# A change to a kernel

A Trainium2 kernel in raw Bass for eight cores. Each change is traced through the code before it is run; then its result is given, and at the end why.

## The inputs

From the reference program:

~~~python
kernel_name = 'mk_seq_postln_d1_jaxref_1024_720e92'
def setup_inputs(seed: int = 0):
    np.random.seed(seed)
    _w = jnp.asarray
    def _L0_attn_setup():
        import jax, jax.numpy as jnp
        import numpy as np
        EPS_LAM = 1e-08
        LN_EPS = 1e-05
        def _linear_recurrence(lam, values):
            B, T, D = values.shape
            a = jnp.broadcast_to(lam[None, None, :], (B, T, D))
            def combine(e1, e2):
                a1, b1 = e1
                a2, b2 = e2
                return (a1 * a2, a2 * b1 + b2)
            _, h = jax.lax.associative_scan(combine, (a, values), axis=1)
            return h
        key = jax.random.key(seed)
        ks = jax.random.split(key, 8)
        B, T, D = (8, 8192, 1024)
        x = jax.random.normal(ks[0], (B, T, D), dtype=jnp.float32)
        log_lambda_raw = jax.random.normal(ks[1], (D,), dtype=jnp.float32) * 0.5 - 1.0
        Wb = jax.random.normal(ks[2], (D, D), dtype=jnp.float32) / np.sqrt(D)
        bb = jnp.zeros((D,), dtype=jnp.float32)
        Wc = jax.random.normal(ks[3], (D, D), dtype=jnp.float32) / np.sqrt(D)
        bc = jnp.zeros((D,), dtype=jnp.float32)
        gamma = jnp.ones((D,), dtype=jnp.float32)
        beta = jnp.zeros((D,), dtype=jnp.float32)
        return {'x': x, 'log_lambda_raw': log_lambda_raw, 'Wb': Wb, 'bb': bb, 'Wc': Wc, 'bc': bc, 'gamma': gamma, 'beta': beta}
    _L0_attn_in = _L0_attn_setup()
    def _L0_ffn_setup():
        import jax, jax.numpy as jnp
        import numpy as np
        INT8_MAX = 127.0
        def _absmax_scale(x, axes):
            amax = jnp.max(jnp.abs(x), axis=axes, keepdims=True)
            return jnp.maximum(amax, 1e-12) / INT8_MAX
        key = jax.random.key(seed)
        k1, k2 = jax.random.split(key)
        lhs = jax.random.normal(k1, (4, 8192, 1024), dtype=jnp.float32)
        rhs = jax.random.normal(k2, (1024, 1024), dtype=jnp.float32)
        return {'lhs': lhs, 'rhs': rhs}
    _L0_ffn_in = _L0_ffn_setup()
    _d = {
        "L0_attn_x": _L0_attn_in["x"],
        "L0_attn_log_lambda_raw": _L0_attn_in["log_lambda_raw"],
        "L0_attn_Wb": _L0_attn_in["Wb"],
        "L0_attn_bb": _L0_attn_in["bb"],
        "L0_attn_Wc": _L0_attn_in["Wc"],
        "L0_attn_bc": _L0_attn_in["bc"],
        "L0_attn_gamma": _L0_attn_in["gamma"],
        "L0_attn_beta": _L0_attn_in["beta"],
        "L0_ffn_rhs": _L0_ffn_in["rhs"],
    }
    _x0 = _d["L0_attn_x"]
    _d["L0_attn_x"] = jax.random.normal(jax.random.fold_in(jax.random.key(seed), 1), (8, 8192, 1024), dtype=_x0.dtype)
    del _x0
    return _d
~~~

## The kernel

This version passes the check below. Parts that the changes do not touch are left out, as marked.

~~~python
import contextlib
import numpy as np
import concourse.bass as bass
import concourse.mybir as mybir
from concourse.bass_utils import run_bass_kernel_spmd
F32 = mybir.dt.float32
BF16 = mybir.dt.bfloat16
AF = mybir.ActivationFunctionType
OP = mybir.AluOpType
AX = mybir.AxisListType
C23 = 12582912.0
C52 = 6755399441055744.0
LN_EPS = 1e-5
D = 1024
NDT = D // 128
CT = 256
def build_nc(T=8192):
    NT = T // 128
    NCH = T // CT
    NH = 2 * NCH
    nc = bass.Bass("TRN2", target_bir_lowering=False)
# ... lines 22 to 28 stand in the diff
    bcd = nc.dram_tensor("bc", [D], F32, kind="ExternalInput")
    gad = nc.dram_tensor("gamma", [D], F32, kind="ExternalInput")
    bed = nc.dram_tensor("beta", [D], F32, kind="ExternalInput")
    yd = nc.dram_tensor("y", [T, D], F32, kind="ExternalOutput")
    with contextlib.ExitStack() as stk:
        E = stk.enter_context
        def sbt(name, shape, dt=F32):
            return E(nc.sbuf_tensor(name, shape, dt))
        def sems(names):
            return [E(nc.semaphore(n)) for n in names.split()]
        wbh = sbt("wbh", [128, NDT * D], BF16)
        wbl = sbt("wbl", [128, NDT * D], BF16)
# ... lines 41 to 48 stand in the diff
        xh = sbt("xh", [128, NDT * CT], BF16)
        xl = sbt("xl", [128, NDT * CT], BF16)
        gS = sbt("gS", [128, NDT * CT])
        car = sbt("car", [128, NDT])
# ... lines 53 to 57 left out
        qT = [sbt(f"qT{i}", [128, D], BF16) for i in range(2)]
        junk = sbt("junk", [128, D], BF16)
        idf = sbt("idf", [128, 128])
        small = sbt("small", [128, 64])
        stats = [sbt(f"stats{p}", [128, 32]) for p in range(4)]
        def pl(i, n=1):
            return pool[:, i * D:(i + n) * D]
        X = [pl(0), pl(1)]
        Z = [pl(2), pl(3), pl(4), pl(5)]
# ... lines 67 to 72 stand in the diff
            return G[:, half * 4:half * 4 + 4, tile * 128:tile * 128 + 128]
        def blocks(t):
            return t.rearrange("p (k t) -> p k t", k=4)
# ... lines 76 to 82 stand in the diff
            return w[:].rearrange("p (m k f) -> p m k f", m=7, k=4)[:, m0:m1, k, :]
        def col(o, w=1):
# ... lines 85 to 91 stand in the diff
        def sc(i, nm):
            o = SCI[nm]
            return stats[i % 4][:, o:o + 1]
        ps1 = [E(nc.psum_tensor(f"psa{i}", [128, 512], F32)) for i in range(3)]
        ps2 = [E(nc.psum_tensor(f"psb{i}", [128, 512], F32)) for i in range(3)]
        ps3 = [E(nc.psum_tensor(f"psc{i}", [128, 512], F32)) for i in range(2)]
        ld_lam, ld_bb, ld_g, ld_be, ld_bc = sems("ld_lam ld_bb ld_g ld_be ld_bc")
        ld_wb = sems("ld_wb0 ld_wb1 ld_wb2 ld_wb3 ld_wb4")
        ld_wc = sems("ld_wc0 ld_wc1 ld_wc2 ld_wc3")
        ld_r = sems("ld_r0 ld_r1 ld_r2 ld_r3 ld_r4 ld_r5 ld_r6 ld_r7")
        ld_xT = sems("ld_xT0 ld_xT1")
# ... lines 103 to 113 stand in the diff
        p_m3, v_t3, v_r2, v_s3, a_s3, a_nm3, a_y = sems("p_m3 v_t3 v_r2 v_s3 a_s3 a_nm3 a_y")
        def quarter(w, n, k0=0, k1=NDT):
# ... lines 116 to 118 left out
        with nc.Block() as blk:
            @blk.sync
            def _(e):
                def load_xT(m):
                    if m >= 2:
                        e.wait_ge(a_xh, m - 1)
                        e.wait_ge(g_xl, m - 1)
                    e.dma_start(XT[m % 2][:], xTd.ap()[m]).then_inc(ld_xT[m % 2], 16)
# ... lines 127 to 145 stand in the diff
                        wc_gone(2 + (j - 1) // 2)
                    elif j >= 5:
                        e.wait_ge(a_rq, j - 4)
# ... lines 149 to 156 stand in the diff
                                          qT[j % 2][:]).then_inc(ld_rT[j % 2], 16)
                def turn_q(i):
                    if i >= 2:
                        e.wait_ge(p_m3, 2 * (i - 2) + 2)
                    else:
                        e.wait_ge(ld_rT[i], 64)
                    e.wait_ge(v_q, i + 1)
                    e.dma_start_transpose(qT[i % 2][:].rearrange("p (k f) -> p k f", k=NDT),
                                          qb[i % 2][:]).then_inc(ld_qT[i % 2], 16)
                def store_y(i):
                    e.wait_ge(a_y, i + 1)
                    e.dma_start(bass.AP(yd, i * 128 * D, [[D, 128], [1, D]]), Z[i % 4]).then_inc(st_y[i % 4], 16)
                load_xT(0)
                e.dma_start(ST[0][:, 0:1024], wbTd.ap()[0, :, 0:1024]).then_inc(ld_wb[0], 16)
                e.dma_start(ST[0][:, 1024:2048], wbTd.ap()[0, :, 1024:2048]).then_inc(ld_wb[4], 16)
                load_xT(1)
                for n in range(1, 4):
# ... lines 174 to 219 stand in the diff
                    e.wait_ge(st_y[r], 16 * (NT // 4))
            @blk.gpsimd
            def _(e):
# ... lines 223 to 226 left out
                def x_lo(m):
                    c, h = m // 2, m % 2
                    e.wait_ge(a_xh, m + 1)
                    if c >= 2:
                        e.wait_ge(p_m1, 4 * c)
                    hi, lo = (ah, al) if c == 0 else (xh, xl)
                    e.tensor_tensor(lo[:, h * 1024:(h + 1) * 1024], XT[m % 2][:],
                                    hi[:, h * 1024:(h + 1) * 1024], OP.subtract).then_inc(g_xl, 1)
# ... lines 235 to 285 stand in the diff
                    if c + 2 < NCH:
                        x_lo(2 * c + 4)
                    g_lo(c + 1, 3)
                    g_lo(c + 1, 4)
                    if c + 2 < NCH:
# ... lines 291 to 298 stand in the diff
                    n = 4 * c + g
                    b = n % 3
# ... lines 301 to 305 left out
                    idx = 0
                    for t, (wt, xt) in enumerate(((wbh, hi), (wbl, hi), (wbh, lo))):
# ... lines 308 to 314 left out
                        for kk in range(NDT):
# ... lines 316 to 319 left out
                            for jo in range(2):
                                j = 2 * g + jo
                                ins = e.matmul(ps1[b][:, jo * CT:(jo + 1) * CT],
                                               wt[:, kk * D + j * 128: kk * D + (j + 1) * 128],
                                               xt[:, kk * CT:(kk + 1) * CT],
# ... lines 325 to 354 stand in the diff
                                          csc[:, j:j + 1].broadcast_to([128, 128]), idf[:])
                    ins.then_inc(p_cs, 1)
                def prod(c, r):
# ... lines 358 to 360 left out
                    e.wait_ge(a_ph, 7 * c + r + 1)
                    idx = 0
                    for t, (gt, wt) in enumerate(((ah, wsh), (ah, wsl), (al, wsh))):
# ... lines 364 to 369 stand in the diff
                                           stop=(idx == 11), skip_group_check=True)
                            idx += 1
# ... lines 372 to 378 stand in the diff
                        e.wait_ge(v_scan, 8 * NCH)
                    elif i == NT - 1:
# ... lines 381 to 384 left out
                    for kk in range(NDT):
                        ins = e.matmul(ps[h][:], qT[i % 2][:, kk * 128:(kk + 1) * 128],
                                       qrs[:, kk * D + h * 512: kk * D + (h + 1) * 512],
                                       start=(kk == 0), stop=(kk == NDT - 1))
                    ins.then_inc(p_m3, 1)
                for g in range(4):
# ... lines 391 to 403 stand in the diff
                    prod(c, 6)
                    if c + 2 < NCH:
                        mm1(c + 2, 0)
                        mm1(c + 2, 1)
# ... lines 408 to 418 stand in the diff
            def _(e):
                def w_lo(n):
# ... lines 421 to 447 stand in the diff
                                    apply_absolute_value=True).then_inc(v_mx, 1)
                    e.wait_ge(v_mx, j + 1)
                    e.tensor_scalar(csc[:, j:j + 1], csc[:, j:j + 1], 1e-12, i127, OP.max, OP.mult).then_inc(v_cs, 1)
                    e.wait_ge(v_cs, 2 * j + 1)
# ... lines 452 to 455 left out
                def scan(n):
                    c, g = n // 4, n % 4
                    e.wait_ge(p_m1, n + 1)
# ... lines 459 to 465 stand in the diff
                                             lamc[:, j:j + 1].broadcast_to([128, CT]),
# ... lines 467 to 482 stand in the diff
                    e.wait_ge(a_ph, 7 * c + 3)
                    e.wait_ge(g_pl, 7 * c + 3)
                    e.tensor_tensor(gq(0, 1), gq(0, 1), blocks(Sb[1][:]), OP.subtract).then_inc(v_S, 1)
                def evac(c, n):
                    r, bank, tile, half = ((0, 0, 0, 0), (1, 1, 1, 1), (2, 2, 0, 0), (3, 0, 0, 1), (4, 1, 0, 1),
                                           (5, 0, 1, 0), (5, 0, 1, 1), (6, 2, 1, 0))[n]
                    i = 2 * c + tile
                    e.wait_ge(p_m2, 7 * c + r + 1)
                    zh = Z[i % 4][:, half * 512:(half + 1) * 512]
                    if n in (0, 1, 3, 5):
                        e.wait_ge(g_xc, i + 1)
                        e.tensor_tensor(zh, ps2[bank][:], zh, OP.add).then_inc(v_z, 1)
                    else:
                        e.wait_ge(v_z, 8 * c + (0, 0, 1, 0, 4, 0, 2, 6)[n])
                        e.scalar_tensor_tensor(zh, ps2[bank][:], 1.0, zh, OP.mult, OP.add,
                                               accum_out=sc(i, f"szn{half}")).then_inc(v_z, 1)
# ... lines 499 to 501 left out
                def norm1_t(i):
                    if i == 0:
                        e.wait_ge(a_rq, 4)
                    e.wait_ge(v_z, 8 * (i // 2) + (8 if i % 2 else 5))
                    e.tensor_scalar(sc(i, "mu1"), sc(i, "szn0"), sc(i, "szn1"), -1.0 / D,
                                    OP.add, OP.mult).then_inc(v_s1, 1)
# ... lines 508 to 514 stand in the diff
                    e.wait_ge(g_xb, i + 1)
                    e.scalar_tensor_tensor(Z[i % 4], Tb, sc(i, "rs1"), X[i % 2], OP.mult, OP.add,
                                           accum_out=sc(i, "sr1")).then_inc(v_r1, 1)
                    e.wait_ge(v_r1, i + 1)
                    e.tensor_scalar(sc(i, "mu2"), sc(i, "sr1"), -1.0 / D, None, OP.mult).then_inc(v_s2, 1)
                    mean_bias(sc(i, "mu2"), sc(i, "be2"), v_s2, 2 * i + 1)
                def absmax(i):
                    e.wait_ge(a_n2, i + 1)
                    e.tensor_reduce(sc(i, "am"), Z[i % 4], AX.X, OP.max, apply_absolute_value=True).then_inc(v_am, 1)
                    e.wait_ge(v_am, 3 * i + 1)
                    e.tensor_scalar(sc(i, "sro"), sc(i, "am"), 1e-12, i127, OP.max, OP.mult).then_inc(v_am, 1)
                    e.wait_ge(v_am, 3 * i + 2)
                    e.reciprocal(sc(i, "ivs"), sc(i, "sro")).then_inc(v_am, 1)
                def q_round(i):
                    e.wait_ge(a_A, i + 1)
                    if i >= 2:
                        e.wait_ge(ld_qT[i % 2], 16 * (i // 2))
                    e.tensor_scalar(qb[i % 2][:], Aq, cxc, None, OP.subtract).then_inc(v_q, 1)
                def mm3_evac(i, ps=ps3):
                    for h in range(2):
# ... lines 535 to 541 stand in the diff
                    e.wait_ge(a_A, i + 1)
                    e.scalar_tensor_tensor(Z[i % 4], Tb, 1.0, Z[i % 4], OP.mult, OP.add,
                                           accum_out=sc(i, "sr2")).then_inc(v_r2, 1)
# ... lines 545 to 572 left out
                e.wait_ge(v_om, 3)
                e.wait_ge(ld_bb, 16)
                e.tensor_tensor(bbc, bbc, ics, OP.mult).then_inc(v_om, 1)
# ... lines 576 to 622 stand in the diff
                rhs_clip(1)
# ... lines 624 to 647 left out
                scan(8)
# ... lines 649 to 666 stand in the diff
                    evac(c, 3)
# ... lines 668 to 672 left out
                    evac(c, 5)
# ... lines 674 to 702 stand in the diff
                mm3_evac(NT - 2, ps1)
                mm3_evac(NT - 1)
            @blk.scalar
            def _(e):
# ... lines 707 to 713 left out
                def w_hi(n):
                    if n == 0:
                        for k0 in (0, 4):
                            e.wait_ge(ld_wb[k0], 16)
                            e.copy(quarter(wbh, 0, k0, k0 + 4), stq(0, k0, k0 + 4)).then_inc(a_wh, 1)
# ... lines 719 to 745 stand in the diff
                def rhs_A(j):
                    e.wait_ge(v_cs, 2 * j + 2)
# ... lines 748 to 756 stand in the diff
                    sq, be, va, rs = (sc(i, x + t) for x in ("sq", "be", "va", "rs"))
# ... lines 758 to 766 left out
                def norm2(i):
# ... lines 768 to 773 left out
                    e.activation(Z[i % 4], Z[i % 4], AF.Identity, bias=sc(i, "nm2"),
                                 scale=sc(i, "rs2")).then_inc(a_n2, 1)
                def scale_q(i):
                    e.wait_ge(a_n2, i + 1)
                    e.wait_ge(v_am, 3 * i + 3)
                    if i:
                        e.wait_ge(v_q, i)
                    else:
                        e.wait_ge(a_rq, 5)
                    e.activation(Aq, Z[i % 4], AF.Identity, bias=cxc, scale=sc(i, "ivs")).then_inc(a_A, 1)
                def norm3(i):
                    e.wait_ge(v_r2, i + 1)
                    e.activation(junk[:], Z[i % 4], AF.Square, accum_out=sc(i, "sq3")).then_inc(a_s3, 1)
                    rstd(i, "3", v_s3, a_s3)
                    e.wait_ge(a_s3, 3 * i + 3)
                    e.activation(sc(i, "nm3"), sc(i, "mu3"), AF.Copy, scale=sc(i, "rs3")).then_inc(a_nm3, 1)
                    e.wait_ge(a_nm3, i + 1)
                    e.activation(Z[i % 4], Z[i % 4], AF.Identity, bias=sc(i, "nm3"),
                                 scale=sc(i, "rs3")).then_inc(a_y, 1)
# ... lines 793 to 800 left out
                w_hi(2)
# ... lines 802 to 820 stand in the diff
                rhs_q(0)
# ... lines 822 to 840 left out
                rhs_A(7)
# ... lines 842 to 857 stand in the diff
                    g_hi(c + 1, 5)
                    scale_q(a)
# ... lines 860 to 876 stand in the diff
    B, T, _ = L0_attn_x.shape
    nc = build_nc(T=T)
    nc.finalize()
    def quarters(w):
        return np.ascontiguousarray(np.asarray(w).T.reshape(NDT, 128, 4, 256).transpose(2, 1, 0, 3)).reshape(4, 128, -1)
# ... lines 882 to 890 stand in the diff
        "bc": np.ascontiguousarray(np.asarray(L0_attn_bc)),
# ... lines 892 to 899 left out
~~~

## The check

Each version is built for the chip and then run in the instruction-level simulator with its race detector on. The run must end, and the outputs must be finite and agree with the reference within bounds. A version can fail by a data race, a semaphore race, a deadlock, NaN or inf, wrong values, a read of memory that it has not written, or a refusal by the build. The simulator fills memory that was never written with NaN and refuses most reads of bytes that still belong to an earlier tile.

## Change 1, to the kernel above

~~~diff
--- before.py
+++ after.py
@@ -22,7 +22,7 @@
     xd = nc.dram_tensor("x", [T, D], F32, kind="ExternalInput")
     xTd = nc.dram_tensor("xT", [NH, 128, 4 * CT], F32, kind="ExternalInput")
     wbTd = nc.dram_tensor("wbT", [4, 128, NDT * 256], F32, kind="ExternalInput")
-    wcTd = nc.dram_tensor("wcT", [D, D], F32, kind="ExternalInput")
+    wcTd = nc.dram_tensor("wcT", [4, 128, 2 * D], F32, kind="ExternalInput")
     rhsTd = nc.dram_tensor("rhsT", [D, D], F32, kind="ExternalInput")
     lrd = nc.dram_tensor("lraw", [128, NDT], F32, kind="ExternalInput")
     bbd = nc.dram_tensor("bb", [128, NDT], F32, kind="ExternalInput")
@@ -41,8 +41,8 @@
         wsh = sbt("wsh", [128, 7 * 4 * 512], BF16)
         wsl = sbt("wsl", [128, 7 * 4 * 512], BF16)
         qrs = sbt("qrs", [128, NDT * D], BF16)
-        gam = sbt("gam", [128, D])
-        bet = sbt("bet", [128, D])
+        gb = sbt("gb", [128, 2 * D])
+        gam, bet = gb[:, 0:D], gb[:, D:2 * D]
         bcr = sbt("bcr", [128, D])
         csr = sbt("csr", [128, D])
         XT = [sbt(f"XT{i}", [128, 4 * CT]) for i in range(2)]
@@ -67,6 +67,7 @@
         Tb, Aq = pl(6), pl(7)
         ST = [pl(2 * n, 2) for n in range(4)]
         RS = [csr[:], Z[2], Z[3], Tb, Aq, csr[:], Z[2], Z[3]]
+        SC = [gb[:], ST[1], ST[2], ST[3]]
         WT = [qrs[:].bitcast(F32)[:, i * 2048:(i + 1) * 2048] for i in range(2)]
         G = gS[:].rearrange("p (k t) -> p k t", k=NDT)
         def gq(tile, half):
@@ -76,7 +77,7 @@
         def piece(w, r):
             return blocks(w[:, r * 512:(r + 1) * 512])
         PSRC = [gq(0, 0), blocks(Sb[0][:]), gq(0, 1), blocks(Sb[1][:]), gq(0, 1), gq(1, 0), gq(1, 1)]
-        WP = [2, 4, 0, 5, 1, 3, 6]
+        WP = [0, 4, 1, 5, 2, 3, 6]
         def wcomb(w, m, k):
             return w[:, (m * 4 + k) * 512:(m * 4 + k + 1) * 512]
         def wcombs(w, m0, m1, k):
@@ -85,7 +86,7 @@
             return small[:, o:o + w]
         lamc, omc, bbc, nbb, csc, ics = (col(8 * j, 8) for j in range(6))
         wS, wN, cxc, i127, eps, chi, clo, ncx = (col(48 + j) for j in range(8))
-        u12 = col(56, 4)
+        obb = col(56, 8)
         SCI = {nm: j for j, nm in enumerate(
             ("szn0", "szn1", "mu1", "be1", "sq1", "va1", "rs1", "sr1", "mu2", "be2", "sq2", "va2", "rs2",
              "nm2", "am", "sro", "ivs", "sr2", "mu3", "be3", "sq3", "va3", "rs3", "nm3"))}
@@ -103,11 +104,11 @@
         ld_x = sems("ld_x0 ld_x1")
         st_y = sems("st_y0 st_y1 st_y2 st_y3")
         g_iota, v_id, v_set, a_lam, v_om, a_wh, v_wl, g_wl = sems("g_iota v_id v_set a_lam v_om a_wh v_wl g_wl")
-        a_sc, v_T, a_ch, g_cl, v_cl = sems("a_sc v_T a_ch g_cl v_cl")
-        v_bb, p_bc, v_bc = sems("v_bb p_bc v_bc")
-        v_mx, v_cs, a_rA, v_rc, a_rq, p_cs, v_csr = sems("v_mx v_cs a_rA v_rc a_rq p_cs v_csr")
+        v_T, a_ch, v_cl = sems("v_T a_ch v_cl")
+        v_mx, v_cs, a_rA, v_rc, a_rq, p_cs, a_csr = sems("v_mx v_cs a_rA v_rc a_rq p_cs a_csr")
         ld_rT = sems("ld_rT0 ld_rT1")
-        a_xh, g_xl, p_m1, v_scan, v_car, v_S, a_ph, g_pl = sems("a_xh g_xl p_m1 v_scan v_car v_S a_ph g_pl")
+        a_xh, g_xl, p_m1, v_scan, v_car, a_h, v_S, a_ph, g_pl = sems(
+            "a_xh g_xl p_m1 v_scan v_car a_h v_S a_ph g_pl")
         g_xc, g_xb, p_m2, v_z, v_s1, v_t, a_s1, v_r1 = sems("g_xc g_xb p_m2 v_z v_s1 v_t a_s1 v_r1")
         v_s2, a_s2, a_nm2, a_n2, v_am, a_A, v_q = sems("v_s2 a_s2 a_nm2 a_n2 v_am a_A v_q")
         ld_qT = sems("ld_qT0 ld_qT1")
@@ -127,19 +128,18 @@
                 def load_x(i):
                     if i >= 2:
                         e.wait_ge(v_r1, i - 1)
-                    else:
-                        wc_gone(0)
+                    elif i == 0:
+                        e.wait_ge(v_wl, 1)
                     e.dma_start(X[i % 2], bass.AP(xd, i * 128 * D, [[D, 128], [1, D]])).then_inc(ld_x[i % 2], 16)
                 def load_wc(n):
-                    if n < 2:
-                        e.wait_ge(v_wl, n + 1)
-                    else:
+                    if n == 1:
+                        e.wait_ge(v_wl, 2)
+                    elif n >= 2:
                         e.wait_ge(g_wl, n - 1)
-                    e.dma_start(ST[n].rearrange("p (k f) -> p k f", k=2),
-                                bass.AP(wcTd, n * 128 * D, [[D, 128], [512 * D, 2], [1, D]])).then_inc(ld_wc[n], 16)
+                    e.dma_start(SC[n], wcTd.ap()[n]).then_inc(ld_wc[n], 16)
                 def wc_gone(n):
-                    e.wait_ge(a_ch, 3 * n + 2)
-                    e.wait_ge(g_cl, 2 * n + 1)
+                    e.wait_ge(a_ch, 2 * n + 1)
+                    e.wait_ge(v_T, 4 * n + 4)
                     e.wait_ge(v_cl, 2 * n + 1)
                 def load_r(j):
                     if 1 <= j < 5:
@@ -149,8 +149,7 @@
                     e.dma_start(RS[j], bass.AP(rhsTd, j * 128 * D, [[D, 128], [1, D]])).then_inc(ld_r[j], 16)
                 def turn_r(j):
                     if j == 0:
-                        e.wait_ge(a_ch, 12)
-                        e.wait_ge(g_cl, 8)
+                        e.wait_ge(a_ch, 8)
                         e.wait_ge(v_cl, 8)
                     e.wait_ge(a_rq, j + 1)
                     e.dma_start_transpose(qrs[:].rearrange("p (k f) -> p k f", k=NDT)[:, :, j * 128:(j + 1) * 128],
@@ -174,46 +173,52 @@
                     e.dma_start(ST[n], wbTd.ap()[n]).then_inc(ld_wb[n], 16)
                 load_xT(2)
                 load_xT(3)
-                for n in range(4):
-                    load_wc(n)
+                load_wc(0)
+                load_wc(1)
+                load_x(0)
+                load_wc(2)
+                load_wc(3)
+                e.dma_start(bcr[:], bass.AP(bcd, 0, [[0, 128], [1, D]])).then_inc(ld_bc, 16)
                 load_r(0)
+                load_x(1)
                 load_xT(4)
                 load_xT(5)
-                e.dma_start(bcr[:], bass.AP(bcd, 0, [[0, 128], [1, D]])).then_inc(ld_bc, 16)
-                load_x(0)
-                e.dma_start(bet[:], bass.AP(bed, 0, [[0, 128], [1, D]])).then_inc(ld_be, 16)
-                load_x(1)
+                wc_gone(0)
+                e.dma_start(bet, bass.AP(bed, 0, [[0, 128], [1, D]])).then_inc(ld_be, 16)
+                e.dma_start(gam, bass.AP(gad, 0, [[0, 128], [1, D]])).then_inc(ld_g, 16)
                 load_r(1)
                 load_r(2)
                 load_r(3)
                 load_r(4)
-                e.dma_start(gam[:], bass.AP(gad, 0, [[0, 128], [1, D]])).then_inc(ld_g, 16)
                 for j in range(3):
                     turn_r(j)
                     load_r(5 + j)
                 turn_r(3)
                 turn_r(4)
-                for c in range(NCH):
-                    if c:
+                for c in range(NCH - 1):
+                    if c > 1:
                         store_y(2 * c - 2)
-                    if c + 1 < NCH:
-                        load_x(2 * c + 2)
+                    load_x(2 * c + 2)
                     if c == 0:
                         turn_r(5)
                     if c + 3 < NCH:
                         load_xT(2 * c + 6)
+                    if c == 1:
+                        store_y(0)
                     if c == 0:
                         turn_r(6)
                     if c + 3 < NCH:
                         load_xT(2 * c + 7)
                     if c == 0:
                         turn_r(7)
-                    if 0 < c < NCH - 1:
+                    turn_q(2 * c)
+                    if c:
                         store_y(2 * c - 1)
-                    turn_q(2 * c)
-                    if c + 1 < NCH:
-                        load_x(2 * c + 3)
+                    load_x(2 * c + 3)
                     turn_q(2 * c + 1)
+                turn_q(NT - 2)
+                store_y(NT - 4)
+                turn_q(NT - 1)
                 for i in range(NT - 3, NT):
                     store_y(i)
                 for r in range(4):
@@ -235,51 +240,38 @@
                 def wb_lo(n):
                     e.wait_ge(a_wh, n + 2)
                     e.tensor_tensor(quarter(wbl, n), stq(n), quarter(wbh, n), OP.subtract).then_inc(g_wl, 1)
-                def wc_lo_raw(n):
-                    e.wait_ge(a_ch, 3 * n + 1)
-                    e.tensor_tensor(wcombs(wsl, 0, 2, n), ST[n][:, D:2 * D].rearrange("p (m f) -> p m f", m=2),
-                                    wcombs(wsh, 0, 2, n), OP.subtract).then_inc(g_cl, 1)
-                def wc_lo_sum(n):
-                    e.wait_ge(a_ch, 3 * n + 3)
-                    e.tensor_tensor(wcombs(wsl, 3, 5, n), WT[n % 2][:, 0:1024].rearrange("p (m f) -> p m f", m=2),
-                                    wcombs(wsh, 3, 5, n), OP.subtract).then_inc(g_cl, 1)
                 def g_lo(c, r):
                     e.wait_ge(a_ph, 7 * c + r + 1)
                     e.tensor_tensor(piece(al, r), PSRC[r], piece(ah, r), OP.subtract).then_inc(g_pl, 1)
-                def x_rows(i):
+                def x_bc(i):
                     e.wait_ge(ld_x[i % 2], 16 * (i // 2 + 1))
-                    if i < 2:
-                        e.wait_ge(a_ch, 5)
+                    if i == 0:
+                        e.wait_ge(ld_bc, 16)
+                        e.wait_ge(a_ch, 3)
+                        e.wait_ge(v_T, 8)
                         e.wait_ge(v_cl, 3)
-                        e.wait_ge(v_bc, 2)
-                    elif i < 4:
+                    elif 2 <= i < 4:
                         e.wait_ge(a_rq, i + 5)
                     if i >= 4:
                         e.wait_ge(st_y[i % 4], 16 * (i // 4))
                     e.tensor_tensor(Z[i % 4], X[i % 2], bcr[:], OP.add).then_inc(g_xc, 1)
+                def x_beta(i):
                     e.wait_ge(g_xc, i + 1)
                     if i == 0:
                         e.wait_ge(ld_be, 16)
-                    e.tensor_tensor(X[i % 2], X[i % 2], bet[:], OP.add).then_inc(g_xb, 1)
+                    e.tensor_tensor(X[i % 2], X[i % 2], bet, OP.add).then_inc(g_xb, 1)
                 x_lo(0)
                 x_lo(1)
                 wb_lo(2)
                 wb_lo(3)
                 x_lo(2)
                 x_lo(3)
-                wc_lo_raw(0)
-                wc_lo_sum(0)
-                for r in range(4):
+                for r in range(7):
                     g_lo(0, r)
-                wc_lo_raw(1)
-                wc_lo_sum(1)
-                for r in range(4, 7):
-                    g_lo(0, r)
-                for n in range(2, 4):
-                    wc_lo_raw(n)
-                    wc_lo_sum(n)
-                x_rows(0)
-                x_rows(1)
+                x_bc(0)
+                x_bc(1)
+                x_beta(0)
+                x_beta(1)
                 for c in range(NCH - 1):
                     for r in range(3):
                         g_lo(c + 1, r)
@@ -291,8 +283,9 @@
                         x_lo(2 * c + 5)
                     g_lo(c + 1, 5)
                     g_lo(c + 1, 6)
-                    x_rows(2 * c + 2)
-                    x_rows(2 * c + 3)
+                    for i in (2 * c + 2, 2 * c + 3):
+                        x_bc(i)
+                        x_beta(i)
             @blk.tensor
             def _(e):
                 def mm1(c, g):
@@ -325,30 +318,8 @@
                                                start=(idx == 0), stop=(idx == 47))
                                 idx += 1
                     ins.then_inc(p_m1, 1)
-                def bias_row():
-                    e.wait_ge(v_bb, 6)
-                    for h, pairs in enumerate((((qT[0], 2), (qT[1], 0)), ((qT[0], 3), (junk, 1)))):
-                        idx = 0
-                        for u, m in pairs:
-                            for t, (uo, wt) in enumerate(((0, wsh), (512, wsh), (0, wsl))):
-                                for kk in range(4):
-                                    if h == 0 and m == 2 and t == 0:
-                                        e.wait_ge(a_ch, 3 * kk + 2)
-                                    if h == 0 and m == 2 and t == 2:
-                                        e.wait_ge(v_cl, 2 * kk + 1)
-                                    if h == 0 and m == 0 and t == 2:
-                                        e.wait_ge(g_cl, 2 * kk + 1)
-                                    if h == 1 and m == 3 and t == 0 and kk == 0:
-                                        e.wait_ge(a_ch, 12)
-                                        e.wait_ge(g_cl, 8)
-                                        e.wait_ge(v_cl, 8)
-                                    ins = e.matmul(ps3[h][:], u[:, uo + kk * 128:uo + (kk + 1) * 128],
-                                                   wcomb(wt, m, kk), start=(idx == 0), stop=(idx == 23))
-                                    idx += 1
-                        ins.then_inc(p_bc, 1)
                 def scale_row():
                     e.wait_ge(v_cs, 16)
-                    e.wait_ge(v_bc, 2)
                     e.wait_ge(v_id, 1)
                     for j in range(NDT):
                         ins = e.transpose(ps3[j // 4][:, (j % 4) * 128:(j % 4 + 1) * 128],
@@ -364,6 +335,8 @@
                         if t == 2:
                             e.wait_ge(g_pl, 7 * c + r + 1)
                         for kk in range(4):
+                            if c == 0 and t < 2:
+                                e.wait_ge((a_ch, v_cl)[t], 2 * kk + (1 if r % 2 == 0 and r < 6 else 2))
                             ins = e.matmul(bank[:], gt[:, r * 512 + kk * 128:r * 512 + (kk + 1) * 128],
                                            wcomb(wt, WP[r], kk),
                                            start=(idx == 0 and r in (0, 1, 2, 6)),
@@ -372,7 +345,7 @@
                     ins.then_inc(p_m2, 1)
                 def mm3(i, h, ps=ps3):
                     if i == 0:
-                        e.wait_ge(v_csr, h + 1)
+                        e.wait_ge(a_csr, h + 1)
                         e.wait_ge(ld_rT[0], 64)
                         e.wait_ge(ld_rT[1], 64)
                     elif i == NT - 2:
@@ -391,13 +364,14 @@
                     mm1(0, g)
                 for g in range(3):
                     mm1(1, g)
-                bias_row()
-                for c in range(NCH):
-                    if c + 1 < NCH:
-                        mm1(c + 1, 3)
+                for c in range(NCH - 1):
+                    mm1(c + 1, 3)
+                    if c == 1:
+                        mm3(0, 0)
+                        mm3(0, 1)
                     for r in range(5):
                         prod(c, r)
-                    if 0 < c < NCH - 1:
+                    if c:
                         mm3(2 * c - 1, 0)
                         mm3(2 * c - 1, 1)
                     prod(c, 5)
@@ -408,11 +382,19 @@
                         if c == 0:
                             scale_row()
                         mm1(c + 2, 2)
-                    if c == NCH - 1:
-                        mm3(2 * c - 1, 0)
-                        mm3(2 * c - 1, 1)
-                    mm3(2 * c, 0, ps3 if c < NCH - 1 else ps1)
-                    mm3(2 * c, 1, ps3 if c < NCH - 1 else ps1)
+                        if c:
+                            mm3(2 * c, 0)
+                            mm3(2 * c, 1)
+                for r in range(5):
+                    prod(NCH - 1, r)
+                mm3(NT - 4, 0)
+                mm3(NT - 4, 1)
+                prod(NCH - 1, 5)
+                prod(NCH - 1, 6)
+                mm3(NT - 3, 0)
+                mm3(NT - 3, 1)
+                mm3(NT - 2, 0, ps1)
+                mm3(NT - 2, 1, ps1)
                 mm3(NT - 1, 0)
                 mm3(NT - 1, 1)
             @blk.vector
@@ -421,27 +403,24 @@
                     e.wait_ge(a_wh, n + 2)
                     e.tensor_tensor(quarter(wbl, n), stq(n), quarter(wbh, n), OP.subtract).then_inc(v_wl, 1)
                 def wc_sums(n):
-                    b, t, om = ST[n], WT[n % 2], omc[:, n:n + 1]
-                    e.wait_ge(a_sc, n + 1)
+                    b, t = SC[n], WT[n % 2]
+                    e.wait_ge(ld_wc[n], 16)
                     if n >= 2:
-                        e.wait_ge(a_ch, 3 * n - 3)
-                        e.wait_ge(g_cl, 2 * n - 2)
-                    e.scalar_tensor_tensor(t[:, 0:512], b[:, 512:1024], om, b[:, 1536:2048],
-                                           OP.mult, OP.subtract).then_inc(v_T, 1)
+                        e.wait_ge(a_ch, 2 * n - 2)
+                    e.tensor_tensor(t[:, 512:1024], b[:, 0:512], b[:, 512:1024], OP.subtract).then_inc(v_T, 1)
+                    e.tensor_tensor(t[:, 0:512], b[:, 0:512], b[:, 1536:2048], OP.subtract).then_inc(v_T, 1)
                     e.wait_ge(v_T, 4 * n + 1)
-                    e.scalar_tensor_tensor(t[:, 1024:1536], b[:, 0:512], om, t[:, 0:512],
-                                           OP.mult, OP.subtract).then_inc(v_T, 1)
-                    e.wait_ge(v_T, 4 * n + 2)
-                    e.tensor_tensor(t[:, 512:1024], b[:, 1536:2048], t[:, 1024:1536], OP.subtract).then_inc(v_T, 1)
+                    e.tensor_tensor(t[:, 1024:1536], b[:, 1536:2048], t[:, 512:1024], OP.subtract).then_inc(v_T, 1)
+                    e.wait_ge(v_T, 4 * n + 3)
                     e.tensor_tensor(t[:, 1536:2048], b[:, 1024:1536], t[:, 1024:1536], OP.subtract).then_inc(v_T, 1)
                 def wc_lo(n):
-                    e.wait_ge(a_ch, 3 * n + 2)
-                    e.scalar_tensor_tensor(wcomb(wsl, 2, n), ST[n][:, 0:512], omc[:, n:n + 1], wcomb(wsh, 2, n),
-                                           OP.mult, OP.subtract).then_inc(v_cl, 1)
-                    e.wait_ge(a_ch, 3 * n + 3)
+                    e.wait_ge(a_ch, 2 * n + 1)
+                    e.tensor_tensor(wcombs(wsl, 0, 3, n), SC[n][:, 512:2048].rearrange("p (m f) -> p m f", m=3),
+                                    wcombs(wsh, 0, 3, n), OP.subtract).then_inc(v_cl, 1)
+                    e.wait_ge(a_ch, 2 * n + 2)
                     e.wait_ge(v_T, 4 * n + 4)
-                    e.tensor_tensor(wcombs(wsl, 5, 7, n), WT[n % 2][:, 1024:2048].rearrange("p (m f) -> p m f", m=2),
-                                    wcombs(wsh, 5, 7, n), OP.subtract).then_inc(v_cl, 1)
+                    e.tensor_tensor(wcombs(wsl, 3, 7, n), WT[n % 2].rearrange("p (m f) -> p m f", m=4),
+                                    wcombs(wsh, 3, 7, n), OP.subtract).then_inc(v_cl, 1)
                 def rhs_max(j):
                     e.wait_ge(ld_r[j], 16)
                     e.tensor_reduce(csc[:, j:j + 1], RS[j], AX.X, OP.max,
@@ -459,7 +438,7 @@
                     if c:
                         e.wait_ge(a_ph, 7 * c - 1 + g // 2)
                         e.wait_ge(g_pl, 7 * c - 1 + g // 2)
-                        e.wait_ge(v_car, c)
+                        e.wait_ge(v_car, 4 * c - 3 + g)
                     for jo in range(2):
                         j = 2 * g + jo
                         e.tensor_tensor_scan(gS[:, j * CT:(j + 1) * CT],
@@ -467,16 +446,15 @@
                                              ps1[n % 3][:, jo * CT:(jo + 1) * CT],
                                              car[:, j:j + 1] if c else nbb[:, j:j + 1],
                                              OP.mult, OP.add).then_inc(v_scan, 1)
-                def carry(c):
-                    e.wait_ge(v_scan, 8 * c + 8)
-                    e.tensor_copy(car[:].unsqueeze(2), G[:, :, CT - 1:CT]).then_inc(v_car, 1)
+                    e.wait_ge(v_scan, 2 * n + 2)
+                    e.tensor_copy(car[:, 2 * g:2 * g + 2].unsqueeze(2),
+                                  G[:, 2 * g:2 * g + 2, CT - 1:CT]).then_inc(v_car, 1)
                 def sum1(c):
-                    e.wait_ge(v_scan, 8 * c + 8)
+                    e.wait_ge(a_h, 8 * c + 8)
                     e.tensor_tensor(blocks(Sb[0][:]), gq(1, 0), gq(1, 1), OP.add).then_inc(v_S, 1)
                 def sum2(c):
                     e.wait_ge(v_S, 4 * c + 1)
                     e.tensor_tensor(blocks(Sb[1][:]), blocks(Sb[0][:]), gq(0, 0), OP.subtract).then_inc(v_S, 1)
-                    e.wait_ge(v_car, c + 1)
                     e.tensor_tensor(gq(1, 0), gq(1, 0), gq(0, 0), OP.subtract).then_inc(v_S, 1)
                 def sum4(c):
                     e.wait_ge(v_S, 4 * c + 2)
@@ -508,7 +486,7 @@
                     mean_bias(sc(i, "mu1"), sc(i, "be1"), v_s1, 2 * i + 1)
                     if i == 0:
                         e.wait_ge(ld_g, 16)
-                    e.scalar_tensor_tensor(Tb, Z[i % 4], sc(i, "mu1"), gam[:], OP.add, OP.mult).then_inc(v_t, 1)
+                    e.scalar_tensor_tensor(Tb, Z[i % 4], sc(i, "mu1"), gam, OP.add, OP.mult).then_inc(v_t, 1)
                 def norm1_r(i):
                     e.wait_ge(v_t, i + 1)
                     e.wait_ge(a_s1, 3 * i + 3)
@@ -535,7 +513,7 @@
                         e.wait_ge(p_m3, 2 * i + h + 1)
                         if h == 0:
                             e.wait_ge(v_am, 3 * i + 2)
-                            e.wait_ge(v_csr, 2)
+                            e.wait_ge(a_csr, 2)
                         e.scalar_tensor_tensor(Tb[:, h * 512:(h + 1) * 512], ps[h][:], sc(i, "sro"),
                                                csr[:, h * 512:(h + 1) * 512], OP.mult, OP.mult).then_inc(v_t3, 1)
                     e.wait_ge(v_t3, 2 * i + 2)
@@ -576,47 +554,32 @@
                 e.wait_ge(v_om, 4)
                 e.tensor_scalar(nbb, bbc, -1.0, None, OP.mult).then_inc(v_om, 1)
                 e.wait_ge(v_om, 5)
-                e.tensor_tensor(u12, bbc[:, 0:4], bbc[:, 4:8], OP.add).then_inc(v_om, 1)
-                e.wait_ge(v_om, 6)
-                e.wait_ge(v_id, 1)
-                for n, (u, dst) in enumerate(((bbc[:, 0:4], qT[0]), (bbc[:, 4:8], qT[1]), (u12, junk))):
-                    ub = u.unsqueeze(2).broadcast_to([128, 4, 128])
-                    e.tensor_copy(blocks(dst[:, 0:512]), ub).then_inc(v_bb, 1)
-                    e.wait_ge(v_bb, 2 * n + 1)
-                    e.tensor_tensor(blocks(dst[:, 512:1024]), ub, blocks(dst[:, 0:512]), OP.subtract).then_inc(v_bb, 1)
+                e.tensor_tensor(obb, bbc, omc, OP.mult).then_inc(v_om, 1)
                 e.wait_ge(v_set, 11)
                 scan(0)
                 scan(1)
+                wc_sums(0)
                 scan(2)
-                wc_sums(0)
+                wc_sums(1)
+                wc_lo(0)
                 scan(3)
-                carry(0)
+                wc_lo(1)
                 sum1(0)
-                wc_lo(0)
                 sum2(0)
-                wc_sums(1)
+                wc_sums(2)
                 sum4(0)
-                wc_lo(1)
+                wc_lo(2)
                 scan(4)
-                wc_sums(2)
+                wc_sums(3)
                 scan(5)
-                wc_lo(2)
-                wc_sums(3)
                 wc_lo(3)
                 rhs_max(0)
                 scan(6)
                 rhs_max(1)
-                for h in range(2):
-                    e.wait_ge(p_bc, h + 1)
-                    if h == 0:
-                        e.wait_ge(ld_bc, 16)
-                    e.tensor_tensor(bcr[:, h * 512:(h + 1) * 512], ps3[h][:],
-                                    bcr[:, h * 512:(h + 1) * 512], OP.add).then_inc(v_bc, 1)
                 scan(7)
-                carry(1)
-                sum1(1)
                 rhs_clip(0)
                 evac(0, 0)
+                sum1(1)
                 sum2(1)
                 rhs_max(2)
                 evac(0, 1)
@@ -649,18 +612,14 @@
                 absmax(1)
                 scan(9)
                 q_round(1)
-                e.wait_ge(p_cs, 1)
-                e.wait_ge(a_rq, 6)
-                for h in range(2):
-                    e.tensor_copy(csr[:, h * 512:(h + 1) * 512], ps3[h][:]).then_inc(v_csr, 1)
                 scan(10)
-                mm3_evac(0)
                 for c in range(1, NCH - 1):
                     a, b = 2 * c, 2 * c + 1
                     scan(4 * c + 7)
-                    carry(c + 1)
+                    if c == 1:
+                        mm3_evac(0)
+                    evac(c, 0)
                     sum1(c + 1)
-                    evac(c, 0)
                     sum2(c + 1)
                     evac(c, 1)
                     evac(c, 2)
@@ -674,29 +633,37 @@
                     evac(c, 6)
                     absmax(a)
                     evac(c, 7)
+                    if c + 2 == NCH:
+                        break
                     norm1_t(b)
                     q_round(a)
                     norm1_r(b)
-                    if c + 2 < NCH:
-                        scan(4 * c + 8)
+                    scan(4 * c + 8)
                     absmax(b)
-                    if c + 2 < NCH:
-                        scan(4 * c + 9)
+                    scan(4 * c + 9)
                     q_round(b)
-                    if c + 2 < NCH:
-                        scan(4 * c + 10)
+                    scan(4 * c + 10)
                     mm3_evac(a)
-                for n in range(5):
-                    evac(NCH - 1, n)
+                evac(NCH - 1, 0)
+                norm1_t(NT - 3)
+                q_round(NT - 4)
+                evac(NCH - 1, 1)
+                norm1_r(NT - 3)
+                evac(NCH - 1, 2)
+                evac(NCH - 1, 3)
+                absmax(NT - 3)
+                evac(NCH - 1, 4)
                 norm1_t(NT - 2)
+                q_round(NT - 3)
                 norm1_r(NT - 2)
+                mm3_evac(NT - 4)
                 evac(NCH - 1, 5)
                 evac(NCH - 1, 6)
                 evac(NCH - 1, 7)
+                absmax(NT - 2)
                 norm1_t(NT - 1)
-                absmax(NT - 2)
+                q_round(NT - 2)
                 norm1_r(NT - 1)
-                q_round(NT - 2)
                 mm3_evac(NT - 3)
                 absmax(NT - 1)
                 q_round(NT - 1)
@@ -719,27 +686,28 @@
                     else:
                         e.wait_ge(ld_wb[n], 16)
                         e.copy(quarter(wbh, n), stq(n)).then_inc(a_wh, 1)
-                def wc_scale(n):
+                def wc_hi_raw(n):
                     e.wait_ge(ld_wc[n], 16)
-                    if n == 0:
-                        e.wait_ge(v_om, 1)
-                    e.activation(ST[n][:, D:2 * D], ST[n][:, D:2 * D], AF.Copy,
-                                 scale=omc[:, n + 4:n + 5]).then_inc(a_sc, 1)
-                def wc_hi(n):
-                    e.wait_ge(a_sc, n + 1)
-                    e.copy(wcombs(wsh, 0, 2, n), ST[n][:, D:2 * D].rearrange("p (m f) -> p m f", m=2)).then_inc(a_ch, 1)
-                    e.activation(wcomb(wsh, 2, n), ST[n][:, 0:512], AF.Copy, scale=omc[:, n:n + 1]).then_inc(a_ch, 1)
+                    e.copy(wcombs(wsh, 0, 3, n), SC[n][:, 512:2048].rearrange("p (m f) -> p m f", m=3)).then_inc(a_ch, 1)
+                def wc_hi_sum(n):
                     e.wait_ge(v_T, 4 * n + 4)
                     e.copy(wcombs(wsh, 3, 7, n), WT[n % 2].rearrange("p (m f) -> p m f", m=4)).then_inc(a_ch, 1)
+                def to_h(c, g):
+                    e.wait_ge(v_car, 4 * c + g + 1)
+                    if c == 0 and g == 0:
+                        e.wait_ge(v_om, 6)
+                    for j in (2 * g, 2 * g + 1):
+                        e.activation(gS[:, j * CT:(j + 1) * CT], gS[:, j * CT:(j + 1) * CT], AF.Identity,
+                                     bias=obb[:, j:j + 1], scale=omc[:, j:j + 1]).then_inc(a_h, 1)
                 def g_hi(c, r):
                     if c:
                         e.wait_ge(p_m2, 7 * (c - 1) + r + 1)
                     elif r == 0:
                         e.wait_ge(p_m1, 4)
                     if r == 0:
-                        e.wait_ge(v_scan, 8 * c + 4)
+                        e.wait_ge(a_h, 8 * c + 4)
                     elif r in (2, 6):
-                        e.wait_ge(v_scan, 8 * c + 8)
+                        e.wait_ge(a_h, 8 * c + 8)
                     else:
                         e.wait_ge(v_S, 4 * c + {1: 1, 3: 2, 5: 3, 4: 4}[r])
                     e.copy(piece(ah, r), PSRC[r]).then_inc(a_ph, 1)
@@ -748,9 +716,7 @@
                     e.activation(RS[j], RS[j], AF.Identity, bias=cxc, scale=ics[:, j:j + 1]).then_inc(a_rA, 1)
                 def rhs_q(j):
                     e.wait_ge(v_rc, j + 1)
-                    if j < 2:
-                        e.wait_ge(p_bc, 2)
-                    else:
+                    if j >= 2:
                         e.wait_ge(ld_rT[j % 2], 16 * (j // 2))
                     e.activation(qT[j % 2][:], RS[j], AF.Identity, bias=ncx, scale=1.0).then_inc(a_rq, 1)
                 def rstd(i, t, vsem, asem):
@@ -802,19 +768,28 @@
                 x_hi(2)
                 w_hi(3)
                 x_hi(3)
-                wc_scale(0)
-                wc_scale(1)
-                wc_hi(0)
+                to_h(0, 0)
+                wc_hi_raw(0)
+                to_h(0, 1)
+                wc_hi_sum(0)
+                to_h(0, 2)
+                wc_hi_raw(1)
+                wc_hi_sum(1)
+                to_h(0, 3)
                 for r in range(4):
                     g_hi(0, r)
-                wc_hi(1)
+                wc_hi_raw(2)
+                wc_hi_sum(2)
                 for r in range(4, 7):
                     g_hi(0, r)
-                for n in range(2, 4):
-                    wc_scale(n)
-                    wc_hi(n)
+                wc_hi_raw(3)
+                to_h(1, 0)
+                wc_hi_sum(3)
+                to_h(1, 1)
                 rhs_A(0)
+                to_h(1, 2)
                 rhs_A(1)
+                to_h(1, 3)
                 x_hi(4)
                 x_hi(5)
                 g_hi(1, 0)
@@ -842,16 +817,29 @@
                 rhs_q(6)
                 norm1(1)
                 rhs_q(7)
+                to_h(2, 0)
                 norm2(1)
+                to_h(2, 1)
                 scale_q(1)
+                e.wait_ge(p_cs, 1)
+                e.wait_ge(a_rq, 6)
+                for h in range(2):
+                    e.copy(csr[:, h * 512:(h + 1) * 512], ps3[h][:]).then_inc(a_csr, 1)
+                to_h(2, 2)
                 for c in range(1, NCH - 1):
                     a, b = 2 * c, 2 * c + 1
-                    norm3(a - 2)
+                    if c > 1:
+                        norm3(a - 2)
+                    to_h(c + 1, 3)
                     if c + 2 < NCH:
                         x_hi(2 * c + 4)
                         x_hi(2 * c + 5)
-                    for r in range(4):
-                        g_hi(c + 1, r)
+                    g_hi(c + 1, 0)
+                    g_hi(c + 1, 1)
+                    if c == 1:
+                        norm3(0)
+                    g_hi(c + 1, 2)
+                    g_hi(c + 1, 3)
                     norm1(a)
                     g_hi(c + 1, 4)
                     norm2(a)
@@ -860,17 +848,24 @@
                     g_hi(c + 1, 6)
                     norm1(b)
                     norm3(a - 1)
+                    if c + 2 < NCH:
+                        to_h(c + 2, 0)
                     norm2(b)
+                    if c + 2 < NCH:
+                        to_h(c + 2, 1)
                     scale_q(b)
-                norm3(NT - 4)
+                    if c + 2 < NCH:
+                        to_h(c + 2, 2)
                 norm1(NT - 2)
                 norm2(NT - 2)
+                norm3(NT - 4)
+                scale_q(NT - 2)
                 norm1(NT - 1)
-                scale_q(NT - 2)
                 norm2(NT - 1)
+                norm3(NT - 3)
                 scale_q(NT - 1)
-                for i in range(NT - 3, NT):
-                    norm3(i)
+                norm3(NT - 2)
+                norm3(NT - 1)
     return nc
 def kernel(L0_attn_x, L0_attn_log_lambda_raw, L0_attn_Wb, L0_attn_bb,
            L0_attn_Wc, L0_attn_bc, L0_attn_gamma, L0_attn_beta, L0_ffn_rhs):
@@ -882,9 +877,13 @@
     def halves(x):
         x = x.reshape(T // CT, CT, 2, 4, 128).transpose(0, 2, 4, 3, 1)
         return np.ascontiguousarray(x).reshape(T // CT * 2, 128, 4 * CT)
+    def pairs(w):
+        b = np.asarray(w).T.reshape(2, 4, 128, 2, 512)
+        return np.ascontiguousarray(np.stack([b[0, :, :, 1], b[0, :, :, 0], b[1, :, :, 0], b[1, :, :, 1]],
+                                             axis=2)).reshape(4, 128, 2 * D)
     base = {
         "wbT": quarters(L0_attn_Wb),
-        "wcT": np.ascontiguousarray(np.asarray(L0_attn_Wc).T),
+        "wcT": pairs(L0_attn_Wc),
         "rhsT": np.ascontiguousarray(np.asarray(L0_ffn_rhs).T),
         "lraw": np.ascontiguousarray(np.asarray(L0_attn_log_lambda_raw).reshape(NDT, 128).T),
         "bb": np.ascontiguousarray(np.asarray(L0_attn_bb).reshape(NDT, 128).T),
~~~

### Trace

1. The hunks in order.
   - `wcTd` becomes `[4, 128, 2*D]`.
   - `gam` and `bet` become halves of `gb`. `SC[0]` is `gb`; `SC[1..3]` are `ST[1..3]`.
   - `WP` is permuted, and `u12` becomes `obb`, columns 56..63 of `small`.
   - Semaphores `a_sc, g_cl, v_bb, p_bc, v_bc, v_csr` go; `a_csr` and `a_h` come.
   - Sync: changed waits in `load_x`, `load_wc`, `wc_gone`, `turn_r`, with loads and stores reordered.
   - GpSimd: the wc low parts go, and `x_rows` splits into `x_bc` and `x_beta`.
   - PE: `bias_row` goes, `prod` for c=0 gains weight waits, and `mm3` calls move.
   - Vector: new `wc_sums` and `wc_lo`, `carry` folded into `scan`, the sums gated by `a_h`, a new order in the tail.
   - ScalarE: `wc_hi_raw`, `wc_hi_sum`, in-place `to_h`, the `csr` copy, a new order.
   - Host: `pairs` packs Wc.

2. Are the packed weights the same seven combinations? `pairs` stacks B12, B11, B21, B22 in columns 0, 512, 1024, 1536. Raw slots 0..2 come from 512:2048, so they hold B11, B21, B22. `wc_sums` forms t1 = B12-B11, t0 = B12-B22, t2 = B22-t1, t3 = B21-t2, the same combinations as before apart from the scaling by `omc`. The old `WP` `[2,4,0,5,1,3,6]` read B11, t1, B21, t2, B22, t0, t3. The new `[0,4,1,5,2,3,6]` reads the same list.

3. Does moving `omc` from the weights to the activations keep the algebra? The old path used om·Wc on g, plus a bias row of om·Wc on `bbc`. `to_h` computes om·g + `obb`, and `obb` = `bbc`·`omc`. The two agree. `obb` makes `v_om` 6, and `to_h(0,0)` waits for 6. The columns end at 63 of 64.

4. Does in-place `to_h` destroy the carry? `scan(n)` waits `v_scan` 2n+2, copies `car`, and increments `v_car`. `to_h(c,g)` waits 4c+g+1. A later `scan` waits `v_car` 4c-3+g: for c=1, g=0 that is 1, the right copy. `a_h` grows by 8 per chunk, so `g_hi` r=0 at 8c+4 covers j=0..3, and `sum1` at 8c+8 covers all. The next chunk's scans wait `a_ph` and `g_pl` at 7c-1+g//2, after every reader of their half. Closed.

5. Are the shared buffers released in time?
   - `a_ch` runs raw n = 2n+1, sum n = 2n+2. `wc_gone(n)` asks for 2n+1, `v_T` 4n+4 and `v_cl` 2n+1, which are all the readers of `SC[n]`.
   - `bet` and `gam` load after `wc_gone(0)`.
   - `x_bc(0)` waits `a_ch` 3, `v_T` 8, `v_cl` 3 for `SC[1]`, which is Z[0] and Z[1].
   - `load_x(0)` waits `v_wl` 1 for `ST[0]`, and `load_x(1)` follows it on the queue.
   - `turn_r(0)` waits `a_ch` 8 and `v_cl` 8 before it overwrites `qrs`, that is both `WT` buffers.
   
   For kk=0, `prod(0,0)` waits `a_ch` 1 and `v_cl` 1, the raw slots; r=1 waits 2 and 2. Closed.

6. Does the startup order block? Vector runs scan 0, 1, sums 0, scan 2, sums 1, lo 0, scan 3, lo 1, `sum1(0)`. ScalarE runs `to_h(0,0)`, raw 0, `to_h(0,1)`, sum 0, `to_h(0,2)`, raw 1, sum 1, `to_h(0,3)`. `lo 0` needs `a_ch` 2, which needs `v_T` 4, already issued. `to_h(0,2)` needs scan 2, which comes before lo 0. `sum1(0)` needs `a_h` 8, and `to_h(0,3)` needs scan 3, which is earlier. Later, `lo 3` needs `a_ch` 8 and ScalarE needs only scan 4 and sums 3 by then. No cycle.

7. Is `csr` safe from a PSUM conflict? PE transposes into `ps3`, `p_cs` releases the ScalarE copies, and `mm3(0,h)` waits `a_csr` h+1. ScalarE may read PSUM and write SBUF. Closed.

8. A middle trip, c=1. Vector: scan 11, `mm3_evac(0)`, `evac(1,0)`, `sum1(2)`. PE: `mm1(2,3)`, `mm3(0,*)`, then the products. `evac(1,0)` needs `p_m2` 8 and `g_xc` 3. `evac(1,1)` is tile 1, i=3, so it needs `g_xc` 4; that needs `load_x(3)`, which waits `v_r1` 2, so `norm1_r(1)`. The printed order puts `absmax(1)` and `q_round(1)` before the c=1 loop, and `absmax(1)` needs `a_n2` 2, from a normalisation that follows row tile 1's residual. In general `norm1_r(b)` precedes the next trip's evacuations here: "norm1_t(b) / q_round(a) / norm1_r(b)". At the end of the trip, `to_h(3,0)` needs scan 12, which comes before `absmax(3)`, so that interleaving drains.

9. The last trip, c = NCH-2, now breaks after `evac(c, 7)`, before `norm1_r(b)` with b = NT-3. The tail is then:
   `evac(NCH-1, 0)`, `norm1_t(NT-3)`, `q_round(NT-4)`, `evac(NCH-1, 1)`, `norm1_r(NT-3)`.
   Which row tile does `evac(NCH-1, 1)` need? Its tuple is `(1, 1, 1, 1)`: tile 1, so i = 2(NCH-1)+1 = NT-1. Since n=1 is in `(0, 1, 3, 5)`, it executes `e.wait_ge(g_xc, i + 1)`, that is `g_xc` ≥ NT.

10. Who supplies `g_xc` = NT? `x_bc` increments once per tile, so the NT-th increment is `x_bc(NT-1)`. That first waits `ld_x[i % 2]` at 16*(i//2+1), the completion of `load_x(NT-1)`. On sync, `load_x(2*c+3)` at c=NCH-2 is `load_x(NT-1)`, and it runs `e.wait_ge(v_r1, i - 1)`: `v_r1` ≥ NT-2. `norm1_r(i)` itself waits `v_r1` i+1 right after its own increment, so NT-2 is reached by `norm1_r(NT-3)`. With T=8192, NT=64: `evac(31,1)` wants `g_xc` 64, `x_bc(63)` wants `load_x(63)`, which wants `v_r1` 62, made by `norm1_r(61)`.

11. Can anything break this ring? `norm1_r(61)` stands behind `evac(31,1)` on the Vector queue, which is strict FIFO by the Trainium skill's PSUM page. X[1] is the buffer in question: `norm1_r(61)` still has to read it, so the load is right to wait. Could an unprinted line have called `norm1_r(61)` already? The printed tail calls it explicitly, and the loop's own call lies beyond the `break`; a second call would also disturb the exact `v_r1` count. Tile 0 does not suffer: `evac(31,0)` needs `load_x(62)`, which waits `v_r1` 61 from `norm1_r(60)`, inside the loop.
    The ring is Vector `evac(31,1)` → GpSimd `x_bc(63)` → sync `load_x(63)` → Vector `norm1_r(61)`, behind the first. It closes for any T, because it is stated in NT.

12. Remaining tail: `mm3(NT-4)` needs `q_round(NT-4)`, issued before the blocked evacuation, so PE and ScalarE advance a little and then wait as well. No race or bad value in the places traced comes before this. The fault holds on every schedule, since each edge is a semaphore wait or an engine's queue order. The forecast is that the run stops near its end with Vector, GpSimd and sync waiting on each other.

Verdict before the run: it deadlocks (chance of passing: 3 in 100).

### Result

The version deadlocked.

~~~text
DeadlockException: Deadlock detected!
simulate(): machine quiescent with 5 timeline(s) still parked — deadlock:
  Core 0: DVE waits for PL, PL waits for SP, SP waits for DVE.
  Core 0: DVE is stuck at I-17123 (EventSemaphore, just before kernel.py:472): g_xc (Sem159) is 63 and must be >= 64. PL I-1708 (TensorTensor, kernel.py:257) would add 1, but comes 2 instructions after I-1706, where PL is stuck.
  Core 0: PL is stuck at I-1706 (EventSemaphore, just before kernel.py:257): ld_x1 (Sem125) is 496 and must be >= 512. SP I-722 (DMACopy, kernel.py:133) would add 16, but comes 1 instruction after I-721, where SP is stuck.
  Core 0: SP is stuck at I-721 (EventSemaphore, just before kernel.py:133): v_r1 (Sem166) is 61 and must be >= 62. DVE I-17128 (TensorScalarPtr, kernel.py:494) would add 1, but comes 5 instructions after I-17123, where DVE is stuck; 2 more instructions would add to it.
  Core 0: ACT is stuck at I-20578 (EventSemaphore, just before kernel.py:735): v_r1 (Sem166) is 61 and must be >= 62. DVE I-17128 (TensorScalarPtr, kernel.py:494) would add 1, but comes 5 instructions after I-17123, where DVE is stuck; 2 more instructions would add to it.
  Core 0: PE is stuck at I-12672 (EventSemaphore, just before kernel.py:340): v_z (Sem162) is 249 and must be >= 250. DVE I-17124 (TensorTensor, kernel.py:472) would add 1, but comes 1 instruction after I-17123, where DVE is stuck; 6 more instructions would add to it.
~~~

## Trying a fix

Steps 9 to 11 found this ring: DVE wants g_xc 64 and has 63, PL wants ld_x1 512, SP wants v_r1 62 and has 61. A repair must issue norm1_r(NT - 3) before evac(NCH - 1, 1); load_x's wait protects X[1] and has to stay.

~~~diff
--- before.py
+++ after.py
@@ -648,6 +648,6 @@
                 norm1_t(NT - 3)
                 q_round(NT - 4)
+                norm1_r(NT - 3)
                 evac(NCH - 1, 1)
-                norm1_r(NT - 3)
                 evac(NCH - 1, 2)
                 evac(NCH - 1, 3)
~~~

norm1_r(61) then follows norm1_t(61) and q_round(60), as b does in earlier trips, and ScalarE's norm1(61) waits for no evacuation of the last chunk. v_r1 reaches 62, so load_x(63) and x_bc(63) feed evac(31, 1). No count changes. The risk is a second fault in the rest of the reordered tail, or wrong values that the deadlock hid; the printed tail waits were followed to the end and drain. Chance of passing: 88 in 100.

The patched version passed the check.

The pass confirms that the ring is gone and that no other failure was hidden behind it in the simulator; the patched version was not run on a chip. It cures the fault and gives up `evac(31, 1)` ahead of `norm1_r(61)`. "A repair must issue" is too strong: a separate buffer for row tile 63's `x` would also cut the edge. The forecast on `norm1(61)` and the tail's draining rested partly on left-out lines.

## Why change 1 failed

The deciding rule is in the code: an engine stands at an unmet semaphore wait, and by the Trainium skill's PSUM page VectorE's queue is strict FIFO, so an increment queued behind that wait never comes if the wait itself depends on it, here through GpSimd and sync.

The kernel before the change had the same `load_x` wait, but its loop ran `norm1_r(b)` in every trip, before the last chunk's evacuations. A chip would hang too (not run).

The trace in hindsight. The forecast was right, by the real cause. Steps 9 to 11 decided it, and both the message and the patched version's pass bear them out.

Step 12 errs in one reason: "`mm3(NT-4)` needs `q_round(NT-4)`, issued before the blocked evacuation, so PE and ScalarE advance a little". On PE the five products `prod(NCH-1, r)` stand before `mm3(NT-4, 0)`, and PE is stuck at `v_z` 249, needing 250: 8·31 = 248 plus `evac(31, 0)`. That count belongs to the last chunk, and kernel.py:340 is the matmul in `prod`, so PE does not reach `mm3(60, 0)`. ScalarE stands at `v_r1` 62, before `scale_q(61)`, its first wait for `q_round(60)`, so that rounding does not move it either.

Step 11's claim that `norm1_r(60)` runs inside the loop rested on left-out lines; `v_r1` 61 confirms it. Its "It closes for any T" is too wide: the ring needs the `break`, and `for c in range(1, NCH - 1)` has no trip below T = 768. At T = 8192 it closes.

To carry over. When an engine's tail is reordered so that work on a later tile moves ahead of an earlier tile's last read, follow the later tile's wait through its load to the buffer-release count, and check that the release is not queued behind that wait.
